# A change to a kernel

A Trainium2 kernel in Tile for eight cores. Each change is traced through the code before it is run; then its result is given, and at the end why.

## The inputs

From the reference program:

~~~python
kernel_name = 'mk_adj_resnorm_d2_adj_512_022de6'
def setup_float32(seed: int = 0):
    np.random.seed(seed)
    _w = jnp.asarray
    def _rec_inputs():
        import jax
        import jax.numpy as jnp
        _gk = jax.random.key(0)
        x = -0.0002928 + 1 * jax.random.normal(jax.random.fold_in(_gk, 1), (32, 512, 512), jnp.float32)
        _w = (1.0 + jnp.arange(512, dtype=jnp.float32)) ** -0.5
        _w = _w / _w.mean()
        _pij = jnp.clip(0.03125 * _w[:, None] * _w[None, :], 0.0, 1.0)
        _a = jax.random.uniform(jax.random.fold_in(_gk, 2), (512, 512)) < _pij
        _a = jnp.logical_or(_a, jnp.eye(512, dtype=bool))
        _af = _a.astype(jnp.float32)
        adj = _af
        return x, adj
    x, adj = _rec_inputs()
    def _L0_gnn_setup():
        import jax, jax.numpy as jnp
        import numpy as np
        B, N, D = (4, 2048, 512)
        H, HD = (8, 64)
        key = jax.random.key(0)
        ks = jax.random.split(key, 6)
        x = jax.random.normal(ks[0], (B, N, D), dtype=jnp.float32)
        adj = (jax.random.uniform(ks[1], (N, N)) < 0.1).astype(jnp.float32)
        adj = jnp.maximum(adj, jnp.eye(N, dtype=jnp.float32))
        s = 0.02
        Wq = jax.random.normal(ks[2], (D, H * HD), dtype=jnp.float32) * s
        Wk = jax.random.normal(ks[3], (D, H * HD), dtype=jnp.float32) * s
        Wv = jax.random.normal(ks[4], (D, H * HD), dtype=jnp.float32) * s
        bq = jnp.zeros((H * HD,), dtype=jnp.float32)
        bk = jnp.zeros((H * HD,), dtype=jnp.float32)
        bv = jnp.zeros((H * HD,), dtype=jnp.float32)
        return {'x': x, 'adj': adj, 'Wq': Wq, 'bq': bq, 'Wk': Wk, 'bk': bk, 'Wv': Wv, 'bv': bv}
    _L0_gnn_all = _L0_gnn_setup()
    _L0_gnn_in = {k: v for k, v in _L0_gnn_all.items() if k in ('Wq', 'bq', 'Wk', 'bk', 'Wv', 'bv', )}
    del _L0_gnn_all
    def _L1_gnn_setup():
        import jax, jax.numpy as jnp
        import numpy as np
        B, N, F_IN, F_OUT = (16, 2048, 512, 512)
        key = jax.random.key(0)
        k1, k2, k3 = jax.random.split(key, 3)
        x = jax.random.normal(k1, (B, N, F_IN), dtype=jnp.float32)
        adj = jax.random.uniform(k2, (N, N), dtype=jnp.float32)
        bound = np.sqrt(6.0 / F_OUT)
        weight = jax.random.uniform(k3, (F_IN, F_OUT), dtype=jnp.float32, minval=-bound, maxval=bound)
        bias = jnp.zeros((F_OUT,), dtype=jnp.float32)
        return {'x': x, 'adj': adj, 'weight': weight, 'bias': bias}
    _L1_gnn_all = _L1_gnn_setup()
    _L1_gnn_in = {k: v for k, v in _L1_gnn_all.items() if k in ('weight', 'bias', )}
    del _L1_gnn_all
    return {
        "x": x,
        "adj": adj,
        "L0_gnn_Wq": _L0_gnn_in["Wq"],
        "L0_gnn_bq": _L0_gnn_in["bq"],
        "L0_gnn_Wk": _L0_gnn_in["Wk"],
        "L0_gnn_bk": _L0_gnn_in["bk"],
        "L0_gnn_Wv": _L0_gnn_in["Wv"],
        "L0_gnn_bv": _L0_gnn_in["bv"],
        "L1_gnn_weight": _L1_gnn_in["weight"],
        "L1_gnn_bias": _L1_gnn_in["bias"],
    }
def setup_inputs():
    return {k: jnp.asarray(v).astype(jnp.bfloat16) for k, v in setup_float32(0).items()}
~~~

## The kernel

This version passes the check below.

~~~python
import concourse.bass as bass
import concourse.tile as tile
from concourse import mybir
from concourse.libnrt import get_dma_mask_from_physical, logical_to_physical_core_id, PhysicalAddress
from concourse.masks import make_identity
BF = mybir.dt.bfloat16
F32 = mybir.dt.float32
ALU = mybir.AluOpType
ACTF = mybir.ActivationFunctionType
ET = mybir.EngineType
NB = 4
NT = 4
NC = 4
H = 8
HD = 64
def input_shard_spec():
    return {"x": (("core_a", "core_b", "hbm"), None, None)}
def rank0_route(arm):
    lead = arm.logical - arm.logical % 8
    phys = logical_to_physical_core_id(lead, arm.node_id_4)
    pa = PhysicalAddress.from_phys(phys, node_id=arm.node_id_4)
    return phys, pa
def kernel(tc, ins, outs):
    nc = tc.nc
    out = outs[0]
    x, adj = ins["x"], ins["adj"]
    groups = [list(range(8))]
    from contextlib import ExitStack
    with ExitStack() as st:
        const = st.enter_context(tc.sbuf_pool(name="const", bufs=1))
        io = st.enter_context(tc.sbuf_pool(name="io", bufs=2))
        work = st.enter_context(tc.sbuf_pool(name="work", bufs=2))
        pp = st.enter_context(tc.sbuf_pool(name="pp", bufs=6))
        small = st.enter_context(tc.sbuf_pool(name="small", bufs=8))
        ps_s = st.enter_context(tc.psum_pool(name="ps_s", bufs=2))
        ps_o = st.enter_context(tc.psum_pool(name="ps_o", bufs=2))
        ps_p = st.enter_context(tc.psum_pool(name="ps_p", bufs=2))
        dram = st.enter_context(tc.tile_pool(name="dram", bufs=1, space=bass.MemoryType.DRAM))
        ident = const.tile([128, 128], BF, name="ident")
        make_identity(nc, ident[:])
        xs = []
        for b in range(NB):
            xt = const.tile([128, NT, 512], BF, name=f"x{b}")
            xs.append(xt)
        def load_x(b, eng):
            eng.dma_start(out=xs[b][:], in_=x[b].rearrange("(p t) c -> p t c", t=NT))
        wt = {}
        def load_w(name, eng):
            t = const.tile([128, NC, 512], BF, name=name)
            eng.dma_start(out=t[:], in_=ins[name].rearrange("(k p) o -> p k o", p=128))
            wt[name] = t
        adj_sb = const.tile([128, NT, 512], BF, name="adj_sb")
        bqk = const.tile([128, 2, NC], BF, name="bqk")
        bqk_f = const.tile([128, 2, NC], F32, name="bqk_f")
        bv_b = const.tile([128, 512], BF, name="bv_b")
        bg_b = const.tile([128, 512], BF, name="bg_b")
        load_x(0, nc.sync)
        load_w("L0_gnn_Wq", nc.scalar)
        load_w("L0_gnn_Wk", nc.sync)
        load_w("L0_gnn_Wv", nc.scalar)
        nc.sync.dma_start(out=adj_sb[:], in_=adj.rearrange("(p t) m -> p t m", t=NT))
        nc.gpsimd.dma_start(out=bqk[:, 0, :], in_=ins["L0_gnn_bq"].rearrange("(k p) -> p k", p=128))
        nc.gpsimd.dma_start(out=bqk[:, 1, :], in_=ins["L0_gnn_bk"].rearrange("(k p) -> p k", p=128))
        nc.gpsimd.dma_start(out=bv_b[:], in_=ins["L0_gnn_bv"][:].partition_broadcast(128))
        nc.gpsimd.dma_start(out=bg_b[:], in_=ins["L1_gnn_bias"][:].partition_broadcast(128))
        load_w("L1_gnn_weight", nc.sync)
        load_x(1, nc.scalar)
        load_x(2, nc.sync)
        load_x(3, nc.sync)
        nc.vector.tensor_copy(bqk_f[:], bqk[:])
        maskT = const.tile([128, NT, 512], BF, name="maskT")
        anT = const.tile([128, NT, 512], BF, name="anT")
        mhalf = const.tile([128, NT], F32, name="mhalf")
        nc.vector.memset(mhalf[:], -0.5)
        deg = const.tile([128, NT], F32, name="deg")
        dinv = const.tile([128, NT], F32, name="dinv")
        dpos = const.tile([128, NT], F32, name="dpos")
        diag = const.tile([128, NT, 128], BF, name="diag")
        def prep_adj():
            nc.vector.tensor_reduce(out=deg[:], in_=adj_sb[:], axis=mybir.AxisListType.X, op=ALU.add)
            nc.vector.tensor_scalar(out=dpos[:], in0=deg[:], scalar1=0.0, scalar2=None, op0=ALU.is_gt)
            nc.vector.tensor_scalar(out=dinv[:], in0=deg[:], scalar1=1e-30, scalar2=None, op0=ALU.max)
            nc.gpsimd.tensor_tensor(out=dinv[:], in0=dinv[:], in1=mhalf[:], op=ALU.pow)
            nc.vector.tensor_tensor(out=dinv[:], in0=dinv[:], in1=dpos[:], op=ALU.mult)
            for t in range(NT):
                nc.gpsimd.tensor_scalar(out=diag[:, t, :], in0=ident[:], scalar1=dinv[:, t:t + 1], scalar2=None, op0=ALU.mult)
            for m in range(NT):
                pt = ps_p.tile([128, 512], BF, name="ptT", tag="p")
                for t in range(NT):
                    src = adj_sb[:, t, :].rearrange("p (q m) -> p m q", m=NT)[:, m, :]
                    nc.tensor.transpose(pt[:, t * 128:(t + 1) * 128], src, ident[:])
                nc.vector.tensor_scalar(out=maskT[:, m, :], in0=pt[:], scalar1=0.0, scalar2=None, op0=ALU.not_equal)
            for m in range(NT):
                pt = ps_p.tile([128, 512], F32, name="ptA", tag="p")
                for t in range(NT):
                    src = adj_sb[:, t, :].rearrange("p (q m) -> p m q", m=NT)[:, m, :]
                    nc.tensor.matmul(pt[:, t * 128:(t + 1) * 128], src, diag[:, t, :], start=True, stop=True)
                nc.vector.tensor_scalar(out=anT[:, m, :], in0=pt[:], scalar1=dinv[:, m:m + 1], scalar2=None, op0=ALU.mult)
        rz_all = const.tile([128, NB, 4, 2, 4], F32, name="rz_all")
        S = [dict() for _ in range(NB)]
        def make_proj(b):
            d = S[b]
            xb = xs[b]
            units = []
            def xT_unit(c):
                def f():
                    if c == 0:
                        d["xT"] = work.tile([128, NC, 512], BF, name="xT")
                    pt = ps_p.tile([128, 512], BF, name="ptx", tag="p")
                    for t in range(NT):
                        nc.tensor.transpose(pt[:, t * 128:(t + 1) * 128], xb[:, t, c * 128:(c + 1) * 128], ident[:])
                    nc.vector.tensor_copy(d["xT"][:, c, :], pt[:])
                return f
            def qk_unit(which, m):
                w = wt["L0_gnn_Wq" if which == 0 else "L0_gnn_Wk"]
                def f():
                    if which == 0 and m == 0:
                        d["qT"] = work.tile([128, NC, 512], BF, name="qT")
                        d["kT"] = work.tile([128, NC, 512], BF, name="kT")
                    dst = d["qT" if which == 0 else "kT"]
                    pt = ps_p.tile([128, 512], F32, name="ptq", tag="p")
                    for c in range(NC):
                        nc.tensor.matmul(pt[:], w[:, c, m * 128:(m + 1) * 128], d["xT"][:, c, :], start=(c == 0), stop=(c == NC - 1))
                    nc.scalar.activation(dst[:, m, :], pt[:], ACTF.Identity, bias=bqk_f[:, which, m:m + 1])
                return f
            def v_unit(t):
                def f():
                    if t == 0:
                        d["v"] = work.tile([128, NT, H, HD + 1], BF, name="v")
                        nc.gpsimd.memset(d["v"][:, :, :, HD:HD + 1], 1.0)
                    pt = ps_p.tile([128, 512], F32, name="ptv", tag="p")
                    for c in range(NC):
                        nc.tensor.matmul(pt[:], d["xT"][:, c, t * 128:(t + 1) * 128], wt["L0_gnn_Wv"][:, c, :], start=(c == 0), stop=(c == NC - 1))
                    nc.vector.tensor_tensor(out=d["v"][:, t, :, 0:HD], in0=pt[:].rearrange("p (h e) -> p h e", h=H),
                                            in1=bv_b[:].rearrange("p (h e) -> p h e", h=H), op=ALU.add)
                return f
            for c in range(NC):
                units.append(xT_unit(c))
            for m in range(NC):
                units.append(qk_unit(0, m))
                units.append(qk_unit(1, m))
            for t in range(NT):
                units.append(v_unit(t))
            return units
        def rstd_of(src, n=512):
            stats = small.tile([128, 6], F32, name="stats")
            nc.vector.bn_stats(out=stats[:], in_=src)
            mv = small.tile([128, 2], F32, name="mv")
            nc.vector.bn_aggr(out=mv[:], in_=stats[:])
            rs = small.tile([128, 1], F32, name="rs")
            nc.vector.tensor_scalar(out=rs[:], in0=mv[:, 1:2], scalar1=1e-5, scalar2=None, op0=ALU.add)
            nc.gpsimd.tensor_tensor(out=rs[:], in0=rs[:], in1=mhalf[:, 0:1], op=ALU.pow)
            return mv, rs
        def emit_s(b, pair, j):
            d = S[b]
            s = ps_s.tile([128, 2, 512], F32, name="s")
            for hh in range(2):
                lo = hh * 64
                nc.tensor.matmul(s[:, hh, :], d["kT"][lo:lo + 64, pair, j * 128:(j + 1) * 128],
                                 d["qT"][lo:lo + 64, pair, :], start=True, stop=True)
            p = pp.tile([128, 2, 512], BF, name="p")
            nc.scalar.activation(p[:], s[:], ACTF.Exp, scale=0.125)
            eng = nc.gpsimd if j == 1 else nc.vector
            eng.tensor_tensor(out=p[:], in0=p[:], in1=maskT[:, j:j + 1, :].to_broadcast([128, 2, 512]), op=ALU.mult)
            return p
        def emit_av(b, pair, j, p):
            d = S[b]
            if j == 0:
                d["o"] = [ps_o.tile([128, 2, 2, HD + 1], F32, name="o") for _ in range(2)]
            for half in range(2):
                for ib in range(2):
                    i = half * 2 + ib
                    for hh in range(2):
                        nc.tensor.matmul(d["o"][half][:, ib, hh, :], p[:, hh, i * 128:(i + 1) * 128],
                                         d["v"][:, j, 2 * pair + hh, :], start=(j == 0 and ib == 0 and hh == 0), stop=(j == NT - 1 and ib == 1 and hh == 1))
        def emit_norm(b, pair):
            d = S[b]
            if pair == 0:
                d["r"] = work.tile([128, NT, 512], BF, name="r")
            for half in range(2):
                o = d["o"][half]
                rz = rz_all[:, b, pair, half, :].rearrange("p (i h o) -> p i h o", i=2, h=2)
                nc.vector.reciprocal(rz, o[:, :, :, HD:HD + 1])
                dst = d["r"][:, 2 * half:2 * half + 2, pair * 128:(pair + 1) * 128].rearrange("p i (h e) -> p i h e", h=2)
                nc.vector.tensor_tensor(out=dst, in0=o[:, :, :, 0:HD], in1=rz.to_broadcast([128, 2, 2, HD]), op=ALU.mult)
        def make_gcn(b):
            d = S[b]
            units = []
            def ln1(t):
                def f():
                    if t == 0:
                        d["x1"] = work.tile([128, NT, 512], BF, name="x1")
                        d["x1b"] = work.tile([128, NT, 512], BF, name="x1b")
                    r = d["r"][:, t, :]
                    nc.gpsimd.tensor_tensor(out=r, in0=r, in1=xs[b][:, t, :], op=ALU.add)
                    mv, rs = rstd_of(r)
                    nc.vector.tensor_scalar(out=d["x1"][:, t, :], in0=r, scalar1=mv[:, 0:1], scalar2=rs[:],
                                            op0=ALU.subtract, op1=ALU.mult)
                    nc.gpsimd.tensor_tensor(out=d["x1b"][:, t, :], in0=d["x1"][:, t, :], in1=bg_b[:], op=ALU.add)
                return f
            def g1(k):
                def f():
                    if k == 0:
                        d["uT"] = work.tile([128, NC, 512], BF, name="uT")
                    pt = ps_p.tile([128, 512], F32, name="ptu", tag="p")
                    for m in range(NT):
                        nc.tensor.matmul(pt[:], d["x1"][:, m, k * 128:(k + 1) * 128], anT[:, m, :], start=(m == 0), stop=(m == NT - 1))
                    nc.scalar.copy(d["uT"][:, k, :], pt[:])
                return f
            def g2(t):
                def f():
                    if t == 0:
                        d["y"] = io.tile([128, NT, 512], BF, name="yout")
                    pt = ps_p.tile([128, 512], F32, name="pty", tag="p")
                    for k in range(NC):
                        nc.tensor.matmul(pt[:], d["uT"][:, k, t * 128:(t + 1) * 128], wt["L1_gnn_weight"][:, k, :], start=(k == 0), stop=(k == NC - 1))
                    y = work.tile([128, 512], BF, name="ytmp")
                    nc.vector.tensor_tensor(out=y[:], in0=pt[:], in1=d["x1b"][:, t, :], op=ALU.add)
                    mv, rs = rstd_of(y[:])
                    nc.vector.tensor_scalar(out=d["y"][:, t, :], in0=y[:], scalar1=mv[:, 0:1], scalar2=rs[:],
                                            op0=ALU.subtract, op1=ALU.mult)
                return f
            for t in range(NT):
                units.append(ln1(t))
            for k in range(NC):
                units.append(g1(k))
            for t in range(NT):
                units.append(g2(t))
            units.append(lambda: send(b))
            return units
        recv = [dram.tile([8, 128, NT * 512], BF, name=f"recv{b}") for b in range(NB)]
        coll = tc.collective(replica_groups=groups, shared_outs=[r[:] for r in recv], sems=NB)
        cc = coll.__enter__()
        def send(b):
            y = S[b]["y"]
            yf = y[:].rearrange("p t c -> p (t c)")
            for arm in tc.SwitchCoreId([ET.Pool, ET.SP], n=256):
                rank = arm.logical % 8
                phys0, pa0 = rank0_route(arm)
                mask = get_dma_mask_from_physical(int(arm) % 128, phys0)
                if rank == 0:
                    if b == 0:
                        cc.wait_entry_barrier(synchronizes=[])
                    nc.sync.dma_start(out=out[b].rearrange("(p t) c -> p (t c)", t=NT), in_=yf)
                    inc = 0
                    for r in range(1, 8):
                        ph = logical_to_physical_core_id(arm.logical + r, arm.node_id_4)
                        inc += get_dma_mask_from_physical(ph, phys0).bit_count()
                    cc.wait_inc(cc.sems[b], inc, acquire=[recv[b][:]])
                    for r in range(1, 8):
                        nc.sync.dma_start(out=out[r * NB + b].rearrange("(p t) c -> p (t c)", t=NT), in_=recv[b][r])
                else:
                    cc.remote_dma(recv[b][rank], yf, remote_sem=cc.sems[b], pid=pa0.pnc, routing_id=pa0.rid,
                                  dma_engine_mask=mask)
        for u in make_proj(0):
            u()
        prep_adj()
        steps = [(pair, j) for pair in range(4) for j in range(NT)]
        for b in range(NB):
            fill = []
            if b > 0:
                fill += make_gcn(b - 1)
            if b + 1 < NB:
                fill += make_proj(b + 1)
            n = len(steps)
            done = 0
            prev = None
            for k, (pair, j) in enumerate(steps):
                p = emit_s(b, pair, j)
                if prev is not None:
                    emit_av(b, *prev)
                    if prev[1] == NT - 1:
                        emit_norm(b, prev[0])
                prev = (pair, j, p)
                want = (k + 1) * len(fill) // n
                while done < want:
                    fill[done]()
                    done += 1
            emit_av(b, *prev)
            emit_norm(b, prev[0])
        for u in make_gcn(NB - 1):
            u()
        coll.__exit__(None, None, None)
~~~

## The check

Each version is built for the chip and then run in the instruction-level simulator with its race detector on. The run must end, and the outputs must be finite and agree with the reference within bounds. A version can fail by a data race, a semaphore race, a deadlock, NaN or inf, wrong values, a read of memory that it has not written, or a refusal by the build. The simulator fills memory that was never written with NaN and refuses most reads of bytes that still belong to an earlier tile. Tile gives a tile its slot at its first write; tiles of one tag take their slots in the order in which the code first writes them, while other ready work may be reordered; a deadlock over slots is found when the kernel is built.

## Change 1, to the kernel above

~~~diff
--- before.py
+++ after.py
@@ -36,47 +36,64 @@
         ps_o = st.enter_context(tc.psum_pool(name="ps_o", bufs=2))
         ps_p = st.enter_context(tc.psum_pool(name="ps_p", bufs=2))
         dram = st.enter_context(tc.tile_pool(name="dram", bufs=1, space=bass.MemoryType.DRAM))
-        ident = const.tile([128, 128], BF, name="ident")
-        make_identity(nc, ident[:])
-        xs = []
-        for b in range(NB):
-            xt = const.tile([128, NT, 512], BF, name=f"x{b}")
-            xs.append(xt)
-        def load_x(b, eng):
-            eng.dma_start(out=xs[b][:], in_=x[b].rearrange("(p t) c -> p t c", t=NT))
-        wt = {}
+        xs = [const.tile([128, NT, 512], BF, name=f"x{b}") for b in range(NB)]
+        def xr(b):
+            return x[b].rearrange("(p t) c -> p t c", t=NT)
+        wt = {n: const.tile([128, NC, 512], BF, name=n) for n in
+              ("L0_gnn_Wq", "L0_gnn_Wk", "L0_gnn_Wv", "L1_gnn_weight")}
         def load_w(name, eng):
-            t = const.tile([128, NC, 512], BF, name=name)
-            eng.dma_start(out=t[:], in_=ins[name].rearrange("(k p) o -> p k o", p=128))
-            wt[name] = t
+            eng.dma_start(out=wt[name][:], in_=ins[name].rearrange("(k p) o -> p k o", p=128))
         adj_sb = const.tile([128, NT, 512], BF, name="adj_sb")
         bqk = const.tile([128, 2, NC], BF, name="bqk")
         bqk_f = const.tile([128, 2, NC], F32, name="bqk_f")
         bv_b = const.tile([128, 512], BF, name="bv_b")
         bg_b = const.tile([128, 512], BF, name="bg_b")
-        load_x(0, nc.sync)
-        load_w("L0_gnn_Wq", nc.scalar)
-        load_w("L0_gnn_Wk", nc.sync)
-        load_w("L0_gnn_Wv", nc.scalar)
+        ident = const.tile([128, 128], BF, name="ident")
+        warm = const.tile([128, 512], BF, name="warm")
+        mhalf = const.tile([128, NT], F32, name="mhalf")
+        maskT = const.tile([128, NT, 512], BF, name="maskT")
+        anT = const.tile([128, NT, 512], BF, name="anT")
+        deg = const.tile([128, NT], F32, name="deg")
+        dinv = const.tile([128, NT], F32, name="dinv")
+        dpos = const.tile([128, NT], F32, name="dpos")
+        diag = const.tile([128, NT, 128], BF, name="diag")
+        rz_all = const.tile([128, NB, 4, 2, 4], F32, name="rz_all")
+        actw = const.tile([128, 1], F32, name="actw")
+        vs = []
+        for i in range(2):
+            v = const.tile([128, NT, H, HD + 1], BF, name=f"v{i}")
+            vs.append(v)
+        recv = [dram.tile([8, 128, NT * 512], BF, name=f"recv{b}") for b in range(NB)]
+        coll = tc.collective(replica_groups=groups, shared_outs=[r[:] for r in recv], sems=NB)
+        cc = coll.__enter__()
+        man = tc.manual_schedule(engines={ET.PE, ET.Activation, ET.DVE, ET.Pool, ET.SP})
+        man.__enter__()
+        nc.vector.memset(warm[:], 0.0)
+        nc.vector.memset(mhalf[:], -0.5)
+        nc.vector.memset(actw[:], 0.0)
+        nc.sync.dma_start(out=xs[0][:, 0:2, :], in_=xr(0)[:, 0:2, :])
+        nc.scalar.dma_start(out=xs[0][:, 2:4, :], in_=xr(0)[:, 2:4, :])
+        load_w("L0_gnn_Wq", nc.sync)
+        load_w("L0_gnn_Wk", nc.scalar)
+        make_identity(nc, ident[:])
         nc.sync.dma_start(out=adj_sb[:], in_=adj.rearrange("(p t) m -> p t m", t=NT))
         nc.gpsimd.dma_start(out=bqk[:, 0, :], in_=ins["L0_gnn_bq"].rearrange("(k p) -> p k", p=128))
         nc.gpsimd.dma_start(out=bqk[:, 1, :], in_=ins["L0_gnn_bk"].rearrange("(k p) -> p k", p=128))
         nc.gpsimd.dma_start(out=bv_b[:], in_=ins["L0_gnn_bv"][:].partition_broadcast(128))
         nc.gpsimd.dma_start(out=bg_b[:], in_=ins["L1_gnn_bias"][:].partition_broadcast(128))
+        for i in range(2):
+            nc.gpsimd.memset(vs[i][:, :, :, HD:HD + 1], 1.0)
+        load_w("L0_gnn_Wv", nc.scalar)
+        nc.scalar.activation(actw[:], actw[:], ACTF.Exp)
+        nc.sync.dma_start(out=xs[1][:], in_=xr(1))
         load_w("L1_gnn_weight", nc.sync)
-        load_x(1, nc.scalar)
-        load_x(2, nc.sync)
-        load_x(3, nc.sync)
-        nc.vector.tensor_copy(bqk_f[:], bqk[:])
-        maskT = const.tile([128, NT, 512], BF, name="maskT")
-        anT = const.tile([128, NT, 512], BF, name="anT")
-        mhalf = const.tile([128, NT], F32, name="mhalf")
-        nc.vector.memset(mhalf[:], -0.5)
-        deg = const.tile([128, NT], F32, name="deg")
-        dinv = const.tile([128, NT], F32, name="dinv")
-        dpos = const.tile([128, NT], F32, name="dpos")
-        diag = const.tile([128, NT, 128], BF, name="diag")
-        def prep_adj():
+        nc.sync.dma_start(out=xs[2][:], in_=xr(2))
+        nc.sync.dma_start(out=xs[3][:], in_=xr(3))
+        pw = ps_p.tile([128, 512], F32, name="pw", tag="p")
+        for i in range(6):
+            nc.tensor.matmul(pw[:], warm[:, 0:128], warm[:], start=True, stop=True)
+        S = [dict() for _ in range(NB)]
+        def adj_stats():
             nc.vector.tensor_reduce(out=deg[:], in_=adj_sb[:], axis=mybir.AxisListType.X, op=ALU.add)
             nc.vector.tensor_scalar(out=dpos[:], in0=deg[:], scalar1=0.0, scalar2=None, op0=ALU.is_gt)
             nc.vector.tensor_scalar(out=dinv[:], in0=deg[:], scalar1=1e-30, scalar2=None, op0=ALU.max)
@@ -84,65 +101,50 @@
             nc.vector.tensor_tensor(out=dinv[:], in0=dinv[:], in1=dpos[:], op=ALU.mult)
             for t in range(NT):
                 nc.gpsimd.tensor_scalar(out=diag[:, t, :], in0=ident[:], scalar1=dinv[:, t:t + 1], scalar2=None, op0=ALU.mult)
-            for m in range(NT):
-                pt = ps_p.tile([128, 512], BF, name="ptT", tag="p")
-                for t in range(NT):
-                    src = adj_sb[:, t, :].rearrange("p (q m) -> p m q", m=NT)[:, m, :]
-                    nc.tensor.transpose(pt[:, t * 128:(t + 1) * 128], src, ident[:])
-                nc.vector.tensor_scalar(out=maskT[:, m, :], in0=pt[:], scalar1=0.0, scalar2=None, op0=ALU.not_equal)
-            for m in range(NT):
-                pt = ps_p.tile([128, 512], F32, name="ptA", tag="p")
-                for t in range(NT):
-                    src = adj_sb[:, t, :].rearrange("p (q m) -> p m q", m=NT)[:, m, :]
-                    nc.tensor.matmul(pt[:, t * 128:(t + 1) * 128], src, diag[:, t, :], start=True, stop=True)
-                nc.vector.tensor_scalar(out=anT[:, m, :], in0=pt[:], scalar1=dinv[:, m:m + 1], scalar2=None, op0=ALU.mult)
-        rz_all = const.tile([128, NB, 4, 2, 4], F32, name="rz_all")
-        S = [dict() for _ in range(NB)]
-        def make_proj(b):
-            d = S[b]
-            xb = xs[b]
-            units = []
-            def xT_unit(c):
-                def f():
-                    if c == 0:
-                        d["xT"] = work.tile([128, NC, 512], BF, name="xT")
-                    pt = ps_p.tile([128, 512], BF, name="ptx", tag="p")
-                    for t in range(NT):
-                        nc.tensor.transpose(pt[:, t * 128:(t + 1) * 128], xb[:, t, c * 128:(c + 1) * 128], ident[:])
-                    nc.vector.tensor_copy(d["xT"][:, c, :], pt[:])
-                return f
-            def qk_unit(which, m):
-                w = wt["L0_gnn_Wq" if which == 0 else "L0_gnn_Wk"]
-                def f():
-                    if which == 0 and m == 0:
-                        d["qT"] = work.tile([128, NC, 512], BF, name="qT")
-                        d["kT"] = work.tile([128, NC, 512], BF, name="kT")
-                    dst = d["qT" if which == 0 else "kT"]
-                    pt = ps_p.tile([128, 512], F32, name="ptq", tag="p")
-                    for c in range(NC):
-                        nc.tensor.matmul(pt[:], w[:, c, m * 128:(m + 1) * 128], d["xT"][:, c, :], start=(c == 0), stop=(c == NC - 1))
-                    nc.scalar.activation(dst[:, m, :], pt[:], ACTF.Identity, bias=bqk_f[:, which, m:m + 1])
-                return f
-            def v_unit(t):
-                def f():
-                    if t == 0:
-                        d["v"] = work.tile([128, NT, H, HD + 1], BF, name="v")
-                        nc.gpsimd.memset(d["v"][:, :, :, HD:HD + 1], 1.0)
-                    pt = ps_p.tile([128, 512], F32, name="ptv", tag="p")
-                    for c in range(NC):
-                        nc.tensor.matmul(pt[:], d["xT"][:, c, t * 128:(t + 1) * 128], wt["L0_gnn_Wv"][:, c, :], start=(c == 0), stop=(c == NC - 1))
-                    nc.vector.tensor_tensor(out=d["v"][:, t, :, 0:HD], in0=pt[:].rearrange("p (h e) -> p h e", h=H),
-                                            in1=bv_b[:].rearrange("p (h e) -> p h e", h=H), op=ALU.add)
-                return f
+        def adj_src(t, m):
+            return adj_sb[:, t, :].rearrange("p (q m) -> p m q", m=NT)[:, m, :]
+        def mask_unit(m):
+            pt = ps_p.tile([128, 512], BF, name="ptT", tag="p")
+            for t in range(NT):
+                nc.tensor.transpose(pt[:, t * 128:(t + 1) * 128], adj_src(t, m), ident[:])
+            nc.vector.tensor_scalar(out=maskT[:, m, :], in0=pt[:], scalar1=0.0, scalar2=None, op0=ALU.not_equal)
+        def an_unit(m):
+            pt = ps_p.tile([128, 512], F32, name="ptA", tag="p")
+            for t in range(NT):
+                nc.tensor.matmul(pt[:, t * 128:(t + 1) * 128], adj_src(t, m), diag[:, t, :], start=True, stop=True)
+            nc.vector.tensor_scalar(out=anT[:, m, :], in0=pt[:], scalar1=dinv[:, m:m + 1], scalar2=None, op0=ALU.mult)
+        def xT_unit(b, c2):
+            d = S[b]
+            if c2 == 0:
+                d["xT"] = work.tile([128, NC, 512], BF, name="xT")
+            pt = ps_p.tile([128, 2, 512], BF, name="ptx", tag="p")
+            for t in range(NT):
+                for c in range(2):
+                    nc.tensor.transpose(pt[:, c, t * 128:(t + 1) * 128], xs[b][:, t, (2 * c2 + c) * 128:(2 * c2 + c + 1) * 128], ident[:])
+            if b == 0 and c2 == 0:
+                nc.scalar.copy(d["xT"][:, 0:2, :], pt[:])
+            else:
+                nc.vector.tensor_copy(d["xT"][:, 2 * c2:2 * c2 + 2, :], pt[:])
+        def qk_unit(b, which, m):
+            d = S[b]
+            w = wt["L0_gnn_Wq" if which == 0 else "L0_gnn_Wk"]
+            if which == 0 and m == 0:
+                d["qT"] = work.tile([128, NC, 512], BF, name="qT")
+                d["kT"] = work.tile([128, NC, 512], BF, name="kT")
+            dst = d["qT" if which == 0 else "kT"]
+            pt = ps_p.tile([128, 512], F32, name="ptq", tag="p")
             for c in range(NC):
-                units.append(xT_unit(c))
-            for m in range(NC):
-                units.append(qk_unit(0, m))
-                units.append(qk_unit(1, m))
-            for t in range(NT):
-                units.append(v_unit(t))
-            return units
-        def rstd_of(src, n=512):
+                nc.tensor.matmul(pt[:], w[:, c, m * 128:(m + 1) * 128], d["xT"][:, c, :], start=(c == 0), stop=(c == NC - 1))
+            nc.scalar.activation(dst[:, m, :], pt[:], ACTF.Identity, bias=bqk_f[:, which, m:m + 1])
+        def v_unit(b, t):
+            d = S[b]
+            d["v"] = vs[b % 2]
+            pt = ps_p.tile([128, 512], F32, name="ptv", tag="p")
+            for c in range(NC):
+                nc.tensor.matmul(pt[:], d["xT"][:, c, t * 128:(t + 1) * 128], wt["L0_gnn_Wv"][:, c, :], start=(c == 0), stop=(c == NC - 1))
+            nc.vector.tensor_tensor(out=d["v"][:, t, :, 0:HD], in0=pt[:].rearrange("p (h e) -> p h e", h=H),
+                                    in1=bv_b[:].rearrange("p (h e) -> p h e", h=H), op=ALU.add)
+        def row_stats(src):
             stats = small.tile([128, 6], F32, name="stats")
             nc.vector.bn_stats(out=stats[:], in_=src)
             mv = small.tile([128, 2], F32, name="mv")
@@ -151,7 +153,11 @@
             nc.vector.tensor_scalar(out=rs[:], in0=mv[:, 1:2], scalar1=1e-5, scalar2=None, op0=ALU.add)
             nc.gpsimd.tensor_tensor(out=rs[:], in0=rs[:], in1=mhalf[:, 0:1], op=ALU.pow)
             return mv, rs
-        def emit_s(b, pair, j):
+        def normalise(dst, src, mv, rs):
+            nc.vector.tensor_scalar(out=dst, in0=src, scalar1=mv[:, 0:1], scalar2=rs[:], op0=ALU.subtract, op1=ALU.mult)
+        def emit_s(k):
+            b, r = divmod(k, 16)
+            pair, j = divmod(r, NT)
             d = S[b]
             s = ps_s.tile([128, 2, 512], F32, name="s")
             for hh in range(2):
@@ -160,11 +166,18 @@
                                  d["qT"][lo:lo + 64, pair, :], start=True, stop=True)
             p = pp.tile([128, 2, 512], BF, name="p")
             nc.scalar.activation(p[:], s[:], ACTF.Exp, scale=0.125)
+            d[("p", r)] = p
+        def emit_mask(k):
+            b, r = divmod(k, 16)
+            j = r % NT
+            p = S[b][("p", r)]
             eng = nc.gpsimd if j == 1 else nc.vector
             eng.tensor_tensor(out=p[:], in0=p[:], in1=maskT[:, j:j + 1, :].to_broadcast([128, 2, 512]), op=ALU.mult)
-            return p
-        def emit_av(b, pair, j, p):
-            d = S[b]
+        def emit_av(k):
+            b, r = divmod(k, 16)
+            pair, j = divmod(r, NT)
+            d = S[b]
+            p = d.pop(("p", r))
             if j == 0:
                 d["o"] = [ps_o.tile([128, 2, 2, HD + 1], F32, name="o") for _ in range(2)]
             for half in range(2):
@@ -172,65 +185,54 @@
                     i = half * 2 + ib
                     for hh in range(2):
                         nc.tensor.matmul(d["o"][half][:, ib, hh, :], p[:, hh, i * 128:(i + 1) * 128],
-                                         d["v"][:, j, 2 * pair + hh, :], start=(j == 0 and ib == 0 and hh == 0), stop=(j == NT - 1 and ib == 1 and hh == 1))
-        def emit_norm(b, pair):
-            d = S[b]
-            if pair == 0:
-                d["r"] = work.tile([128, NT, 512], BF, name="r")
-            for half in range(2):
-                o = d["o"][half]
-                rz = rz_all[:, b, pair, half, :].rearrange("p (i h o) -> p i h o", i=2, h=2)
-                nc.vector.reciprocal(rz, o[:, :, :, HD:HD + 1])
-                dst = d["r"][:, 2 * half:2 * half + 2, pair * 128:(pair + 1) * 128].rearrange("p i (h e) -> p i h e", h=2)
-                nc.vector.tensor_tensor(out=dst, in0=o[:, :, :, 0:HD], in1=rz.to_broadcast([128, 2, 2, HD]), op=ALU.mult)
-        def make_gcn(b):
-            d = S[b]
-            units = []
-            def ln1(t):
-                def f():
-                    if t == 0:
-                        d["x1"] = work.tile([128, NT, 512], BF, name="x1")
-                        d["x1b"] = work.tile([128, NT, 512], BF, name="x1b")
-                    r = d["r"][:, t, :]
-                    nc.gpsimd.tensor_tensor(out=r, in0=r, in1=xs[b][:, t, :], op=ALU.add)
-                    mv, rs = rstd_of(r)
-                    nc.vector.tensor_scalar(out=d["x1"][:, t, :], in0=r, scalar1=mv[:, 0:1], scalar2=rs[:],
-                                            op0=ALU.subtract, op1=ALU.mult)
-                    nc.gpsimd.tensor_tensor(out=d["x1b"][:, t, :], in0=d["x1"][:, t, :], in1=bg_b[:], op=ALU.add)
-                return f
-            def g1(k):
-                def f():
-                    if k == 0:
-                        d["uT"] = work.tile([128, NC, 512], BF, name="uT")
-                    pt = ps_p.tile([128, 512], F32, name="ptu", tag="p")
-                    for m in range(NT):
-                        nc.tensor.matmul(pt[:], d["x1"][:, m, k * 128:(k + 1) * 128], anT[:, m, :], start=(m == 0), stop=(m == NT - 1))
-                    nc.scalar.copy(d["uT"][:, k, :], pt[:])
-                return f
-            def g2(t):
-                def f():
-                    if t == 0:
-                        d["y"] = io.tile([128, NT, 512], BF, name="yout")
-                    pt = ps_p.tile([128, 512], F32, name="pty", tag="p")
-                    for k in range(NC):
-                        nc.tensor.matmul(pt[:], d["uT"][:, k, t * 128:(t + 1) * 128], wt["L1_gnn_weight"][:, k, :], start=(k == 0), stop=(k == NC - 1))
-                    y = work.tile([128, 512], BF, name="ytmp")
-                    nc.vector.tensor_tensor(out=y[:], in0=pt[:], in1=d["x1b"][:, t, :], op=ALU.add)
-                    mv, rs = rstd_of(y[:])
-                    nc.vector.tensor_scalar(out=d["y"][:, t, :], in0=y[:], scalar1=mv[:, 0:1], scalar2=rs[:],
-                                            op0=ALU.subtract, op1=ALU.mult)
-                return f
-            for t in range(NT):
-                units.append(ln1(t))
+                                         d["v"][:, j, 2 * pair + hh, :],
+                                         start=(j == 0 and ib == 0 and hh == 0), stop=(j == NT - 1 and ib == 1 and hh == 1))
+            if j == NT - 1:
+                if pair == 0:
+                    d["r"] = work.tile([128, NT, 512], BF, name="r")
+                for half in range(2):
+                    o = d["o"][half]
+                    rz = rz_all[:, b, pair, half, :].rearrange("p (i h o) -> p i h o", i=2, h=2)
+                    nc.vector.reciprocal(rz, o[:, :, :, HD:HD + 1])
+                    dst = d["r"][:, 2 * half:2 * half + 2, pair * 128:(pair + 1) * 128].rearrange("p i (h e) -> p i h e", h=2)
+                    nc.vector.tensor_tensor(out=dst, in0=o[:, :, :, 0:HD], in1=rz.to_broadcast([128, 2, 2, HD]), op=ALU.mult)
+        def ln1_add(b, t):
+            d = S[b]
+            if t == 0:
+                d["x1"] = work.tile([128, NT, 512], BF, name="x1")
+                d["x1b"] = work.tile([128, NT, 512], BF, name="x1b")
+            r = d["r"][:, t, :]
+            nc.gpsimd.tensor_tensor(out=r, in0=r, in1=xs[b][:, t, :], op=ALU.add)
+        def ln1_stats(b, t):
+            d = S[b]
+            d[("ln", t)] = row_stats(d["r"][:, t, :])
+        def ln1_norm(b, t):
+            d = S[b]
+            mv, rs = d.pop(("ln", t))
+            normalise(d["x1"][:, t, :], d["r"][:, t, :], mv, rs)
+            nc.gpsimd.tensor_tensor(out=d["x1b"][:, t, :], in0=d["x1"][:, t, :], in1=bg_b[:], op=ALU.add)
+        def g1(b, k):
+            d = S[b]
+            if k == 0:
+                d["uT"] = work.tile([128, NC, 512], BF, name="uT")
+            pt = ps_p.tile([128, 512], F32, name="ptu", tag="p")
+            for m in range(NT):
+                nc.tensor.matmul(pt[:], d["x1"][:, m, k * 128:(k + 1) * 128], anT[:, m, :], start=(m == 0), stop=(m == NT - 1))
+            nc.scalar.copy(d["uT"][:, k, :], pt[:])
+        def g2(b, t):
+            d = S[b]
+            if t == 0:
+                d["y"] = io.tile([128, NT, 512], BF, name="yout")
+            pt = ps_p.tile([128, 512], F32, name="pty", tag="p")
             for k in range(NC):
-                units.append(g1(k))
-            for t in range(NT):
-                units.append(g2(t))
-            units.append(lambda: send(b))
-            return units
-        recv = [dram.tile([8, 128, NT * 512], BF, name=f"recv{b}") for b in range(NB)]
-        coll = tc.collective(replica_groups=groups, shared_outs=[r[:] for r in recv], sems=NB)
-        cc = coll.__enter__()
+                nc.tensor.matmul(pt[:], d["uT"][:, k, t * 128:(t + 1) * 128], wt["L1_gnn_weight"][:, k, :], start=(k == 0), stop=(k == NC - 1))
+            y = work.tile([128, 512], BF, name="ytmp", bufs=4)
+            nc.vector.tensor_tensor(out=y[:], in0=pt[:], in1=d["x1b"][:, t, :], op=ALU.add)
+            d[("y", t)] = (y, *row_stats(y[:]))
+        def ln2_norm(b, t):
+            d = S[b]
+            y, mv, rs = d.pop(("y", t))
+            normalise(d["y"][:, t, :], y[:], mv, rs)
         def send(b):
             y = S[b]["y"]
             yf = y[:].rearrange("p t c -> p (t c)")
@@ -252,32 +254,92 @@
                 else:
                     cc.remote_dma(recv[b][rank], yf, remote_sem=cc.sems[b], pid=pa0.pnc, routing_id=pa0.rid,
                                   dma_engine_mask=mask)
-        for u in make_proj(0):
+        LAG = 3
+        NS = 16 * NB
+        from functools import partial as P
+        ext = {}
+        def at(slot, f):
+            ext.setdefault(slot, []).append(f)
+        units = {k: [] for k in range(NS)}
+        def spread(lst, lo, hi):
+            n = hi - lo
+            for i, u in enumerate(lst):
+                units[lo + i * n // len(lst)].append(u)
+        def proj(b):
+            u = [P(xT_unit, b, 0), P(xT_unit, b, 1), P(qk_unit, b, 0, 0), P(qk_unit, b, 1, 0)]
+            u += [P(v_unit, b, t) for t in range(NT)]
+            for m in range(1, NC):
+                u += [P(qk_unit, b, 0, m), P(qk_unit, b, 1, m)]
+            return u
+        def gcn1(b):
+            return [P(g1, b, k) for k in range(NC)]
+        def gcn2(b):
+            return [P(g2, b, t) for t in range(NT)]
+        xT_unit(0, 0)
+        xT_unit(0, 1)
+        nc.vector.tensor_copy(bqk_f[:], bqk[:])
+        for w in range(2):
+            qk_unit(0, w, 0)
+        mask_unit(0)
+        mask_unit(1)
+        spread([P(v_unit, 0, 0), P(mask_unit, 2), P(v_unit, 0, 1), P(mask_unit, 3), P(v_unit, 0, 2), P(v_unit, 0, 3), P(qk_unit, 0, 0, 1), P(qk_unit, 0, 1, 1)], 0, 4)
+        at(4, adj_stats)
+        spread([P(qk_unit, 0, 0, 2), P(qk_unit, 0, 1, 2), P(qk_unit, 0, 0, 3), P(qk_unit, 0, 1, 3)] + proj(1)
+               + [P(an_unit, m) for m in range(4)], 4, 16)
+        spread(proj(2), 16, 26)
+        spread(gcn1(0) + gcn2(0), 26, 32)
+        spread(proj(3), 32, 43)
+        spread(gcn1(1), 43, 48)
+        spread(gcn2(1), 48, 56)
+        spread(gcn1(2) + gcn2(2), 56, 64)
+        for b in range(NB - 1):
+            e = 16 * (b + 1) + LAG
+            for t in range(NT):
+                at(e + t // 2, P(ln1_add, b, t))
+                at(e + 1 + t // 2, P(ln1_stats, b, t))
+                at(e + 2 + t // 2, P(ln1_norm, b, t))
+        pend = []
+        def run_unit(u):
             u()
-        prep_adj()
-        steps = [(pair, j) for pair in range(4) for j in range(NT)]
-        for b in range(NB):
-            fill = []
-            if b > 0:
-                fill += make_gcn(b - 1)
-            if b + 1 < NB:
-                fill += make_proj(b + 1)
-            n = len(steps)
-            done = 0
-            prev = None
-            for k, (pair, j) in enumerate(steps):
-                p = emit_s(b, pair, j)
-                if prev is not None:
-                    emit_av(b, *prev)
-                    if prev[1] == NT - 1:
-                        emit_norm(b, prev[0])
-                prev = (pair, j, p)
-                want = (k + 1) * len(fill) // n
-                while done < want:
-                    fill[done]()
-                    done += 1
-            emit_av(b, *prev)
-            emit_norm(b, prev[0])
-        for u in make_gcn(NB - 1):
+            if u.func is g2:
+                pend.append((P(ln2_norm, *u.args)))
+                if u.args[1] == NT - 1:
+                    pend.append(P(send, u.args[0]))
+        for k in range(NS + LAG):
+            if k < NS:
+                emit_s(k)
+            if 1 <= k <= NS:
+                emit_mask(k - 1)
+            old, pend[:] = pend[:], []
+            us = units.get(k, [])
+            h = (len(us) + 1) // 2
+            for u in us[:h]:
+                run_unit(u)
+            if k >= LAG:
+                emit_av(k - LAG)
+            for u in us[h:]:
+                run_unit(u)
+            for f in ext.get(k, []):
+                f()
+            for f in old:
+                f()
+        for f in pend:
+            f()
+        b = NB - 1
+        for t in range(NT):
+            ln1_add(b, t)
+        for t in range(NT):
+            ln1_stats(b, t)
+            if t:
+                ln1_norm(b, t - 1)
+        ln1_norm(b, NT - 1)
+        for u in gcn1(b):
             u()
+        for u in gcn2(b):
+            u()
+            if u.args[1]:
+                ln2_norm(b, u.args[1] - 1)
+        ln2_norm(b, NT - 1)
+        send(b)
+        man.__exit__(None, None, None)
         coll.__exit__(None, None, None)
~~~

### Trace

1. The diff, in order.
- Constant tiles are declared first. `x0`..`x3`, the weights, `maskT`, `anT` and `diag` keep their shapes. New are `warm`, `actw` and `vs` (two V tiles).
- `coll.__enter__()` moves to the front, and `tc.manual_schedule` over PE, Activation, DVE, Pool and SP covers the body.
- The loads are reordered, and x0 is split in two. Six warm-up matmuls write `pw` (tag "p").
- `prep_adj` splits into `adj_stats`, `mask_unit` and `an_unit`.
- `xT_unit` handles two chunks in one [128,2,512] bf16 bank. V goes to `vs[b % 2]`.
- Attention splits into `emit_s`, `emit_mask` and `emit_av` with LAG = 3. LN splits into add, stats and norm; `ytmp` gets bufs=4.
- A slot table replaces the fill loop, and `send` is queued through `pend`.

2. PSUM space. `s` is 2*512*4 = 4096 bytes, so two banks, times two bufs: 4 banks. `o` is 2*2*65*4 = 1040 bytes, one bank each: 2. Tag "p" has at most 2048 bytes (`ptx` is 2*512*2 = 2048): 2 banks. The total is 8 of 8, and `pw` shares tag "p".

3. First writers. `warm`, `mhalf` and `actw` are memset on Vector before the matmuls, the pow and the Exp. x0 rows 0:2 and 2:4 together cover NT = 4. `ident` is built before the first transpose. `bqk_f[:]` is copied from both loaded halves before `qk_unit(0, w, 0)`. Every new name has a writer ahead of its reader.

4. Is the ones column of V lost now that `v_unit` no longer writes it? `nc.gpsimd.memset(vs[i][:, :, :, HD:HD + 1], 1.0)` fills column 64 of both tiles once. `v_unit` writes only `0:HD`, so the column survives all four batches.

5. Does the two-chunk transpose damage its neighbour? Each output starts at (c*512 + t*128)*2 bytes, a multiple of 4, in runs of 128. The Trainium skill's PSUM page says a 2-byte transpose writes pairs as 4-byte words and never accumulates; even aligned runs land at their own addresses. Cleared bits do not alter data. The copy takes `pt[:]`, all eight blocks written, into `xT` chunks 2*c2..2*c2+1.

6. Fixed order makes a forward wait a deadlock, so the slot table is run by hand. Slots 0..4 hold 8 units at 2 per slot: v0 and mask2 at 0; v1 and mask3 at 1; v2 and v3 at 2; both pair-1 Q/K units at 3. `emit_s(4)` at k=4 reads pair 1, written at k=3. `emit_mask(2)` at k=3 reads mask 2, and `emit_mask(3)` at k=4 reads mask 3. `emit_av(0)` at k=3 has V already.

7. Slots 4..16 hold 4+16+4 = 24 units at 2 per slot. Q/K pairs 2 and 3 of batch 0 come at 4 and 5, ahead of `emit_s(8)`. `proj(1)` fills 6..13, ahead of `emit_s(16)`; `an_unit` comes at 14 and 15. `adj_stats` runs at the end of k=4, so `dinv` and `diag` exist by then. `proj(2)` ends at 16+150//16 = 25, `proj(3)` at 32+165//16 = 42, ahead of `emit_s(32)` and `emit_s(48)`.

8. Can batch 2's V overwrite batch 0's while still needed? `v_unit(2, 0)` is index 4, slot 16+40//16 = 18. It is the only unit there, so h = 1 and it precedes `emit_av(15)`, which belongs to batch 0 and reads `vs[0]`. That read has j = 15 % 4 = 3, token block 3; the write is block 0, last read by `emit_av(12)` at k=15. Blocks 1, 2 and 3 are written at 19, 19 and 20, after `emit_av(15)`. For batch 3, index 4 is slot 34 against `emit_av(31)`, again j=3, and the rest come at 35 or later. The values remain right, and tile dependencies order the remaining pairs.

9. Slot reuse elsewhere. `p`: `emit_s(k)` allocates while k-1..k-3 live, so 4 of 6. qT(2) is first written at slot 17, after `emit_s(15)`; qT(3) at 33, after `emit_s(31)`. xT(2) at 16 follows the last use of xT(0) at 5. r(2) appears at k=38, after r(0) is finished at 22. x1(2) at 53 follows g1(0) at 28; x1b(2) follows g2(0) at 31. The two `o` tiles are allocated at j=0 and both are read at the preceding j=3. Each unit's "p" tile is consumed inside its own unit. None waits on a later release.

10. `small` has 8 slots per tag. Around k=52..53 the open mv/rs pairs are at most two from `g2` plus four from LN1, under 8. `ytmp` holds at most two to four results before `ln2_norm`, normally one, since `gcn2(0)` puts two at k=29 and they close at k=30, after that slot's one new tile: three of 4.

11. LN order. For e = 19: adds of t=0,1 at 19; stats 0,1 and adds 2,3 at 20; norms 0,1 and stats 2,3 at 21; norms 2,3 at 22. `emit_av(15)`, which finishes `r`, is at 18. `g1(0, 0)` is at 26. Batches 1 and 2 finish norms at 38 and 54, ahead of 43 and 56. `g2` results are normalised the next trip, and `send` follows the t=3 norm in `pend`. The last batch runs straight-line with every norm before `send`.

12. Accumulation groups. Attention keeps `start` only at j=0, ib=0, hh=0 in each `o` bank; later groups use disjoint columns with bits cleared, then overwrite, as the PSUM page of the Trainium skill describes. `emit_av` calls stay in order, and other matmuls use other banks. `an_unit` starts four groups in one bank with `start=True, stop=True`, none of which accumulates afterwards.

13. Collective. Can rank 0 block a peer? Its wait in `send(b)` needs pushes from ranks 1..7, which never wait on rank 0's later work; the entry is made earlier, not later. Each batch keeps its own `recv[b]` and `cc.sems[b]`. Reuse of `yout` for b=2 depends on `send(0)`, already emitted. How the fixed schedule treats the core switch is not printed.

14. New operands are legal: Pool touches only SBUF, Scalar copies PSUM to SBUF, and pow stays on Pool. Constants grow by about 9 KiB while `work` loses V. The riskiest access is `v_unit(2, 0)` before `emit_av(15)`, closed by the `j` index in `d["v"][:, j, 2 * pair + hh, :]`. The forecast is a pass, with the remaining doubt on the manual schedule around the collective.

Verdict before the run: it passes the check (chance of passing: 77 in 100).

### Result

The version passed the check.

## Why change 1 passed

A near version read memory that it had not written, or went out of bounds:

~~~text
concourse.bass_interp.WorkerFailure: Worker process crashed during simulation: 2 (exit code 1)
Worker 2 raised RuntimeError: Attempt to read data for sbuf tensor x1_2203 (id: 163) accessed memory that's potentially conflicting with
- x1_763 (line 202, id: 62)
~~~

From that version to this one:

~~~diff
--- before.py
+++ after.py
@@ -291,12 +291,12 @@
         spread(proj(3), 32, 43)
         spread(gcn1(1), 43, 48)
-        spread(gcn2(1), 48, 53)
-        spread(gcn1(2) + gcn2(2), 53, 64)
+        spread(gcn2(1), 48, 56)
+        spread(gcn1(2) + gcn2(2), 56, 64)
         for b in range(NB - 1):
             e = 16 * (b + 1) + LAG
             for t in range(NT):
                 at(e + t // 2, P(ln1_add, b, t))
-                at(e + 1 + t, P(ln1_stats, b, t))
-                at(e + 2 + t, P(ln1_norm, b, t))
+                at(e + 1 + t // 2, P(ln1_stats, b, t))
+                at(e + 2 + t // 2, P(ln1_norm, b, t))
         pend = []
         def run_unit(u):
~~~

The easiest break is `g1(2, 0)`: its matmuls read `x1` for all four `m`, so all four `ln1_norm(2, t)` must be issued first. A read waits only for writes that the code issues before it, and `tc.manual_schedule`, whose code is not printed, appears to keep the engines in the order of issue.

For batch 2, `e` = 51. `at(e + 2 + t // 2, P(ln1_norm, b, t))` puts the norms at slots 53, 53, 54, 54, and `spread(gcn1(2) + gcn2(2), 56, 64)` puts the first `g1` at 56.

The near version put the norms at `e + 2 + t`, that is 53 to 56, and spread the same eight units from 53, so its `g1` calls fell at 53, 54, 55 and 57. At 53 the unit also runs ahead of the `ext` callbacks, so `g1(2, 0)` read batch 2's `x1` before any row of it was written. The `x1` tag has two slots, so batch 2 takes over batch 0's. The message fits: reading `x1_2203` touched bytes of `x1_763`; the names carry no batch, but with two slots only batches 2 and 3 take over an earlier `x1`, and batch 3 normalises every row before its first `g1`, so these are batches 2 and 0. Batches 0 and 1 were safe there too: norms end at 24 and 40, ahead of 26 and 43.

The deciding rule, that the simulator refuses most reads of bytes that still belong to an earlier tile, comes from the check, and the message shows such a refusal.

On a chip. No chip run of this version is shown, and a pass in the simulator leaves that open.

The trace in hindsight. The forecast was right; step 11 decided it: norms done at 54, `g1` from 56.

Step 6 named only a deadlock as the price of a misplaced unit; in the near version the price was a refused read, since a read issued before its write does not wait for it.

Step 7: "4+16+4 = 24 units at 2 per slot" is 4+14+4 = 22; `an_unit` falls at 13, 14, 14, 15. Its "150//16" and "165//16" are 130//14 and 143//14, giving the same slots.

Step 8: "40//16" is 40//14, giving the same slot. "It is the only unit there" is false: `qk_unit(2, 1, 0)` shares slot 18, so `v_unit(2, 0)` follows `emit_av(15)`. "19, 19 and 20" is 19, 20, 21; "slot 34" is 35.

Step 14 repeats the false order in "`v_unit(2, 0)` before `emit_av(15)`".

Step 13 rested on unprinted handling of the core switch; the run settles that in the simulator only.

To carry over. When units are moved in a hand-written slot table, compute for each batch the slot of the last writer and of the first reader of a reused tile, including the order of units and callbacks inside a slot. Count the list that is spread before dividing by its length.
